# A change to a kernel

A Trainium2 kernel in Tile for eight cores. Each change is traced through the code before it is run; then its result is given, and at the end why.

## The inputs

From the reference program:

~~~python
kernel_name = 'mk_prb_d1_jaxref_r8_7d2ec1'
~~~

The reference program's inputs, by name, type and shape, before any split over the cores:

~~~text
L0_attn_x: bfloat16 [8, 512, 256]
L0_attn_Wq: bfloat16 [256, 2048]
L0_attn_Wk: bfloat16 [256, 512]
L0_attn_Wv: bfloat16 [256, 512]
L0_attn_Wo: bfloat16 [2048, 256]
L0_ffn_SU_ug: bfloat16 [256]
L0_ffn_SU_dp: bfloat16 [1024]
L0_ffn_Wscale_ug: bfloat16 [2048]
L0_ffn_Wscale_dp: bfloat16 [256]
L0_ffn_W_up: bfloat16 [1024, 256]
L0_ffn_W_gate: bfloat16 [1024, 256]
L0_ffn_W_down: bfloat16 [256, 1024]
~~~

## The kernel

This version passes the check below.

~~~python
import numpy as np
from concourse import mybir, bass
BF = mybir.dt.bfloat16
F32 = mybir.dt.float32
ACT = mybir.ActivationFunctionType
OP = mybir.AluOpType
WARM = 14
LIMIT = 2.0**100
POOL_T2 = (3, 4, 6, 8)
DVE_ADD = {1: 1, 2: 1, 3: 2, 4: 2, 5: 1, 6: 2, 7: 1}
CORES = ("core_a", "core_b", "hbm")
def input_shard_spec():
    return {
        "L0_attn_x": (CORES, None, None),
        "L0_ffn_W_up": (CORES, None),
        "L0_ffn_W_gate": (CORES, None),
        "L0_ffn_W_down": (CORES, None),
        "L0_ffn_Wscale_dp": (CORES,),
    }
def _tables():
    import ml_dtypes
    bf = ml_dtypes.bfloat16
    inv = 1.0 / 10000.0 ** (np.arange(0, 64, 2, dtype=np.float32) / 64.0)
    ang = np.arange(512, dtype=np.float32)[None, :] * inv[:, None]
    cos = np.tile(np.cos(ang), (4, 1))
    sin = np.tile(np.sin(ang), (4, 1))
    rope = np.stack([cos, sin], axis=1).astype(bf)
    h = np.array([[1.0]])
    while h.shape[0] < 128:
        h = np.block([[h, h], [h, -h]])
    rot = np.zeros((2, 2, 32, 2, 2, 32))
    for g in range(2):
        for i in range(32):
            rot[g, 1, i, g, 0, i] = -1.0
            rot[g, 0, i, g, 1, i] = 1.0
    sq = np.stack([np.eye(128), h, -h, np.triu(np.ones((128, 128))), rot.reshape(128, 128)], axis=1).astype(bf)
    return rope, sq
def kernel(tc, ins, outs):
    nc = tc.nc
    out = outs[0]
    rope_np, sq_np = _tables()
    rope_d = nc.inline_tensor(rope_np, name="rope_table")
    sq_d = nc.inline_tensor(sq_np, name="square_table")
    groups = [list(range(8))]
    flat = lambda ap: ap.rearrange("p a b -> p (a b)")
    with (
        tc.sbuf_pool(name="const", bufs=1) as cp,
        tc.sbuf_pool(name="work", bufs=2) as wp,
        tc.psum_pool(name="bank", bufs=6) as bankp,
        tc.psum_pool(name="ot", bufs=1) as otp,
        tc.psum_pool(name="acc", bufs=1) as accp,
    ):
        x_sb = cp.tile([128, 4, 256], BF, name="x_sb")
        nc.scalar.preload_act_table(ACT.Sqrt)
        for h in range(2):
            nc.sync.dma_start(
                out=x_sb[:, 2 * h : 2 * h + 2, :],
                in_=ins["L0_attn_x"][0, 256 * h : 256 * h + 256, :].rearrange("(t p) c -> p t c", p=128),
            )
        sq = cp.tile([128, 5, 128], BF, name="sq")
        nc.sync.dma_start(out=sq[:], in_=sq_d[:, :, :])
        vec = cp.tile([26, 128], BF, name="vec")
        nc.gpsimd.dma_start(out=vec[0:16, :], in_=ins["L0_ffn_Wscale_ug"].rearrange("(a b) -> a b", b=128))
        nc.gpsimd.dma_start(out=vec[16:24, :], in_=ins["L0_ffn_SU_dp"].rearrange("(a b) -> a b", b=128))
        nc.gpsimd.dma_start(out=vec[24:26, :], in_=ins["L0_ffn_SU_ug"].rearrange("(a b) -> a b", b=128))
        wdp = cp.tile([32, 1], BF, name="wdp")
        nc.gpsimd.dma_start(out=wdp[:], in_=ins["L0_ffn_Wscale_dp"].rearrange("(a b) -> a b", b=1))
        wq = cp.tile([128, 4, 2, 512], BF, name="wq")
        def load_q(p):
            nc.sync.dma_start(
                out=wq[:, p],
                in_=ins["L0_attn_Wq"][:, 512 * p : 512 * p + 512].rearrange("(k p) n -> p k n", p=128),
            )
        wk = cp.tile([128, 2, 512], BF, name="wk")
        nc.sync.dma_start(out=wk[:], in_=ins["L0_attn_Wk"].rearrange("(k p) n -> p k n", p=128))
        load_q(0)
        rope = cp.tile([128, 2, 512], BF, name="rope")
        nc.scalar.dma_start(out=rope[:], in_=rope_d[:, :, :])
        load_q(1)
        wu = cp.tile([128, 2, 256], BF, name="wu")
        nc.sync.dma_start(out=wu[:, 0, :], in_=ins["L0_ffn_W_up"][:, :])
        nc.scalar.dma_start(out=wu[:, 1, :], in_=ins["L0_ffn_W_gate"][:, :])
        wd = cp.tile([32, 1024], BF, name="wd")
        nc.sync.dma_start(out=wd[:], in_=ins["L0_ffn_W_down"][:, :])
        load_q(2)
        load_q(3)
        wv = cp.tile([128, 2, 512], BF, name="wv")
        nc.sync.dma_start(out=wv[:], in_=ins["L0_attn_Wv"].rearrange("(k p) n -> p k n", p=128))
        wo = cp.tile([128, 16, 256], BF, name="wo")
        ident, had, nhad, rot = sq[:, 0, :], sq[:, 1, :], sq[:, 2, :], sq[:, 4, :]
        v_sb = cp.tile([128, 4, 8, 65], BF, name="v_sb")
        nc.gpsimd.memset(v_sb[:, :, :, 64:65], 1.0)
        ones = cp.tile([128, 128], BF, name="ones")
        nc.gpsimd.memset(ones[:], 1.0)
        warm = cp.tile([128, 512], BF, name="warm")
        nc.vector.memset(warm[:], 0.0)
        eps = cp.tile([128, 1], F32, name="eps")
        nc.vector.memset(eps[:], 1e-5)
        bank = lambda name: bankp.tile([128, 512], F32, name=name, tag="bank")
        wps = bank("warm_ps")
        for i in range(WARM):
            nc.tensor.matmul(wps[:], lhsT=warm[:, 0:128], rhs=warm[:], start=True, stop=True)
        E = mybir.EngineType
        with tc.manual_schedule(engines={E.PE, E.Activation, E.DVE}):
            stats = cp.tile([128, 4, 6], F32, name="stats")
            mv = cp.tile([128, 4, 2], F32, name="mv")
            rstd = cp.tile([128, 4], F32, name="rstd")
            std = cp.tile([128, 4], F32, name="std")
            shift = cp.tile([128, 4], F32, name="shift")
            xn = cp.tile([128, 4, 256], BF, name="xn")
            def moments(h):
                for t in (2 * h, 2 * h + 1):
                    nc.vector.bn_stats(out=stats[:, t, :], in_=x_sb[:, t, :])
                for t in (2 * h, 2 * h + 1):
                    nc.vector.bn_aggr(out=mv[:, t, :], in_=stats[:, t, :])
                two = slice(2 * h, 2 * h + 2)
                nc.scalar.activation(std[:, two], mv[:, two, 1], ACT.Sqrt, bias=eps[:, 0:1])
            def invert(h):
                two = slice(2 * h, 2 * h + 2)
                nc.vector.reciprocal(rstd[:, two], std[:, two])
            def normalise(t):
                nc.vector.tensor_scalar(
                    xn[:, t, :], x_sb[:, t, :], mv[:, t, 0:1], rstd[:, t : t + 1], OP.subtract, OP.mult
                )
            moments(0)
            moments(1)
            invert(0)
            normalise(0)
            normalise(1)
            invert(1)
            nc.vector.scalar_tensor_tensor(
                out=shift[:, 3:4], in0=mv[:, 3:4, 0], scalar=-1.0, in1=rstd[:, 3:4], op0=OP.mult, op1=OP.mult
            )
            normalise(2)
            nc.scalar.activation(xn[:, 3, :], x_sb[:, 3, :], ACT.Identity, bias=shift[:, 3:4], scale=rstd[:, 3:4])
            xnT = cp.tile([128, 2, 512], BF, name="xnT")
            xt_ps = [
                otp.tile([128, 512], BF, name="xt_ps", tag="ot"),
                accp.tile([128, 512], BF, name="xt_ps", tag="acc"),
            ]
            for t in range(4):
                for k in range(2):
                    nc.tensor.transpose(
                        xt_ps[k][:, 128 * t : 128 * t + 128], xn[:, t, 128 * k : 128 * k + 128], ident
                    )
            wqp = cp.tile([128, 2, 4, 4, 128], BF, name="wqp")
            def regroup_q(eng, p):
                for k in range(2):
                    eng.tensor_copy(
                        wqp[:, k, p].rearrange("c r (b d) -> c r b d", b=2),
                        wq[:, p, k, :].rearrange("c (b r d) -> c r b d", b=2, r=4),
                    )
            regroup_q(nc.vector, 0)
            for p in range(2, 4):
                regroup_q(nc.gpsimd, p)
            nc.vector.tensor_copy(xnT[:, 0, :], xt_ps[0][:])
            regroup_q(nc.vector, 1)
            nc.scalar.activation(xnT[:, 1, :], xt_ps[1][:], ACT.Copy)
            vecT = cp.tile([128, 26], F32, name="vecT")
            frow = cp.tile([128, 8], F32, name="frow")
            ghalf = cp.tile([128, 8], F32, name="ghalf")
            su16 = cp.tile([128, 2], F32, name="su16")
            wT = cp.tile([128, 2, 256], BF, name="wT")
            w_mine = cp.tile([128, 512], BF, name="w_mine")
            we_mine = cp.tile([128, 8, 32], BF, name="we_mine")
            w_all = cp.tile([128, 8, 512], BF, name="w_all")
            we_all = cp.tile([128, 8, 256], BF, name="we_all")
            def prep_transposes():
                vecT_ps = accp.tile([128, 26], BF, name="vecT_ps", tag="acc")
                nc.tensor.transpose(vecT_ps[:], vec[:], sq[0:26, 0, 0:26])
                wT_ps = otp.tile([128, 2, 256], BF, name="wT_ps", tag="ot")
                for k in range(2):
                    for u in range(2):
                        nc.tensor.transpose(
                            wT_ps[:, k, 128 * u : 128 * u + 128], wu[:, u, 128 * k : 128 * k + 128], ident
                        )
                nc.scalar.activation(vecT[:], vecT_ps[:], ACT.Copy)
                nc.scalar.activation(flat(wT[:]), flat(wT_ps[:]), ACT.Copy)
                nc.vector.tensor_scalar(ghalf[:], vecT[:, 8:16], 0.5, None, OP.mult)
                nc.vector.scalar_tensor_tensor(
                    out=frow[:], in0=vecT[:, 16:24], scalar=1.0 / 32.0, in1=vecT[:, 0:8], op0=OP.mult, op1=OP.mult
                )
                nc.vector.tensor_tensor(frow[:], frow[:], ghalf[:], OP.mult)
                nc.vector.tensor_scalar(su16[:], vecT[:, 24:26], 1.0 / 16.0, None, OP.mult)
            butterfly = []
            def prep_up_gate():
                hw_ps = bank("hw_ps")[:].rearrange("p (m f) -> p m f", m=2)
                for m in range(2):
                    for k in range(2):
                        nc.tensor.matmul(
                            hw_ps[:, m, :],
                            lhsT=(nhad if m and k else had),
                            rhs=wT[:, k, :],
                            start=(k == 0),
                            stop=(k == 1),
                        )
                diag = cp.tile([32, 32], BF, name="diag")
                wdpf = cp.tile([32, 1], F32, name="wdpf")
                nc.gpsimd.tensor_copy(wdpf[:], wdp[:])
                nc.gpsimd.tensor_scalar(diag[:], sq[0:32, 0, 0:32], wdpf[:, 0:1], None, OP.mult)
                dT_ps = accp.tile([128, 8, 32], F32, name="dT_ps", tag="acc")
                for i in range(8):
                    nc.tensor.matmul(
                        dT_ps[:, i, :], lhsT=wd[:, 128 * i : 128 * i + 128], rhs=diag[:], start=True, stop=True
                    )
                for m in range(2):
                    nc.vector.tensor_scalar(
                        w_mine[:, 256 * m : 256 * m + 256], hw_ps[:, m, :], su16[:, m : m + 1], None, OP.mult
                    )
                b0 = cp.tile([128, 8, 32], F32, name="b0")
                nc.scalar.activation(flat(b0[:]), flat(dT_ps[:]), ACT.Copy)
                src = b0
                for n, st in enumerate((1, 2, 4)):
                    dst = cp.tile([128, 8, 32], BF if st == 4 else F32, name=f"b{n + 1}")
                    s = src[:].rearrange("p (a h s) c -> p a h (s c)", h=2, s=st)
                    d = dst[:].rearrange("p (a h s) c -> p a h (s c)", h=2, s=st)
                    nc.gpsimd.tensor_tensor(d[:, :, 0, :], s[:, :, 0, :], s[:, :, 1, :], OP.add)
                    nc.gpsimd.tensor_tensor(d[:, :, 1, :], s[:, :, 0, :], s[:, :, 1, :], OP.subtract)
                    src = dst
                butterfly.append(src)
            def prep_down():
                we_ps = otp.tile([128, 8, 32], F32, name="we_ps", tag="ot")
                nc.tensor.matmul(flat(we_ps[:]), lhsT=had, rhs=flat(butterfly[0][:]), start=True, stop=True)
                nc.vector.tensor_tensor(
                    we_mine[:], we_ps[:], frow[:].unsqueeze(2).to_broadcast([128, 8, 32]), OP.mult
                )
                with tc.collective(replica_groups=groups, shared_outs=[w_all[:], we_all[:]], sems=2) as cc:
                    s0, s1 = cc.sems
                    cc.remote_dma_broadcast_einops(w_all[:], w_mine[:], remote_sem=s0, repeat="R p f -> S p R f")
                    cc.remote_dma_broadcast_einops(
                        we_all[:], flat(we_mine[:]), remote_sem=s1, repeat="R p f -> S p R f"
                    )
                    nc.sync.dma_start(out=wo[:], in_=ins["L0_attn_Wo"].rearrange("(k p) n -> p k n", p=128))
                    cc.wait_inc(s0, 16, acquire=[w_all[:]])
                    cc.wait_inc(s1, 16, acquire=[we_all[:]])
            cosb = rope[:, 0:1, :].to_broadcast([128, 2, 512])
            sinb = rope[:, 1:2, :].to_broadcast([128, 2, 512])
            st = cp.tile([128, 4, 5, 512], BF, name="st")
            hT = cp.tile([128, 8, 512], BF, name="hT")
            w_v = w_all[:].rearrange("p r (m f) -> p r m f", m=2)
            class RopeUnit:
                def __init__(self, u, blocks):
                    self.u, self.blocks = u, blocks
                def project(self):
                    self.raw = wp.tile([128, 2, 512], BF, name="raw", tag="raw", bufs=3)
                    for h, (p, r) in enumerate(self.blocks):
                        ps = bank("ps")
                        for k in range(2):
                            nc.tensor.matmul(
                                ps[:],
                                lhsT=wk[:, k, 128 * p : 128 * p + 128] if r == 4 else wqp[:, k, p, r, :],
                                rhs=xnT[:, k, :],
                                start=(k == 0),
                                stop=(k == 1),
                            )
                        nc.scalar.activation(self.raw[:, h, :], ps[:], ACT.Copy)
                def scale(self):
                    self.t1 = wp.tile([128, 2, 512], BF, name="t1", tag="t1", bufs=4)
                    self.t2 = wp.tile([128, 2, 512], BF, name="t2", tag="t2", bufs=4)
                    (nc.gpsimd if self.u in POOL_T2 else nc.vector).tensor_tensor(
                        self.t2[:], self.raw[:], sinb, OP.mult
                    )
                    nc.vector.tensor_tensor(self.t1[:], self.raw[:], cosb, OP.mult)
                def join(self):
                    for h, (p, r) in enumerate(self.blocks):
                        on_dve = h >= 2 - DVE_ADD.get(self.u, 0)
                        po = bank("po")
                        if not on_dve:
                            nc.tensor.matmul(po[:], lhsT=ident, rhs=self.t1[:, h, :], start=True, stop=False)
                        nc.tensor.matmul(po[:], lhsT=rot, rhs=self.t2[:, h, :], start=on_dve, stop=True)
                        if on_dve:
                            nc.vector.tensor_tensor(st[:, p, r, :], po[:], self.t1[:, h, :], OP.add)
                        else:
                            nc.scalar.activation(st[:, p, r, :], po[:], ACT.Copy)
            def v_block(t):
                pool, tag = ((accp, "acc"), (otp, "ot"))[t % 2]
                vps = pool.tile([128, 512], F32, name="vps", tag=tag)
                for k in range(2):
                    nc.tensor.matmul(
                        vps[:],
                        lhsT=xnT[:, k, 128 * t : 128 * t + 128],
                        rhs=wv[:, k, :],
                        start=(k == 0),
                        stop=(k == 1),
                    )
                o, i = v_sb[:, t, :, 0:64], vps[:].rearrange("p (g d) -> p g d", g=8)
                if t < 2:
                    nc.scalar.activation(o, i, ACT.Copy)
                else:
                    nc.vector.tensor_copy(o, i)
            def ffn_block(i):
                halves = [None, None]
                for u in (1, 0):
                    halves[u] = bank("half")[:]
                    for m in range(2):
                        nc.tensor.matmul(
                            halves[u],
                            lhsT=w_v[:, i, m, 128 * u : 128 * u + 128],
                            rhs=xnT[:, m, :],
                            start=(m == 0),
                            stop=(m == 1),
                        )
                th = wp.tile([128, 512], F32, name="th", tag="th", bufs=3)
                nc.scalar.activation(th[:], halves[1], ACT.Tanh, scale=ghalf[:, i : i + 1])
                gt = wp.tile([128, 512], BF, name="gt", tag="gt", bufs=3)
                nc.vector.scalar_tensor_tensor(
                    out=gt[:], in0=th[:], scalar=1.0, in1=halves[1], op0=OP.add, op1=OP.mult
                )
                if i in (5, 6):
                    up = wp.tile([128, 512], BF, name="up", tag="up", bufs=2)
                    nc.scalar.activation(up[:], halves[0], ACT.Copy)
                    nc.gpsimd.tensor_tensor(hT[:, i, :], up[:], gt[:], OP.mult)
                else:
                    nc.vector.tensor_tensor(hT[:, i, :], halves[0], gt[:], OP.mult)
            order = [(p, r) for p in range(4) for r in (4, 0, 1, 2, 3)]
            units = [RopeUnit(u, order[2 * u : 2 * u + 2]) for u in range(10)]
            for n in range(12):
                if n < 10:
                    units[n].project()
                else:
                    ffn_block(n - 10)
                if n >= 2:
                    units[n - 2].join()
                if n < 10:
                    units[n].scale()
                else:
                    v_block(2 * (n - 10))
                    v_block(2 * (n - 10) + 1)
                if n == 0:
                    prep_transposes()
                if n == 1:
                    prep_up_gate()
                if n == 4:
                    prep_down()
                if n == 6:
                    nc.scalar.preload_act_table(ACT.Exp)
            we_v = we_all[:].rearrange("p r (i c) -> p r i c", i=8)
            ge_mask = sq[:, 3:4, :].to_broadcast([128, 8, 128])
            rall = cp.tile([128, 4, 4, 2, 4], F32, name="rall")
            def score_unit(t, p, kb):
                q0 = 128 * t
                pt = wp.tile([128, 2, 4, 128], BF, name="pt", tag="pt", bufs=10)
                ps = [bank("ps") for b in range(2)]
                for b in range(2):
                    nc.tensor.matmul(
                        ps[b][:].rearrange("p (r q) -> p r q", r=4),
                        lhsT=st[64 * b : 64 * b + 64, p, 4, 128 * kb : 128 * kb + 128],
                        rhs=st[64 * b : 64 * b + 64, p, 0:4, q0 : q0 + 128],
                        start=True,
                        stop=True,
                    )
                for b in range(2):
                    nc.scalar.activation(pt[:, b].rearrange("p r q -> p (r q)"), ps[b][:], ACT.Exp, scale=0.125)
                return pt
            def mask_unit(n, t, kb, pt):
                fp = pt[:].rearrange("p a r q -> p (a r) q")
                if kb == t and n % 2 and t > 0:
                    nc.vector.tensor_tensor(fp, fp, ge_mask, OP.mult)
                else:
                    sign = 1 if kb == t else -1
                    nc.gpsimd.affine_select(
                        out=fp,
                        in_=fp,
                        pattern=[[0, 8], [sign, 128]],
                        compare_op=OP.is_ge if kb == t else OP.is_gt,
                        fill=0.0,
                        base=0,
                        channel_multiplier=-sign,
                    )
            def pv_half(t, p, b, pts, on, slot=None, on_act=False):
                kbs = sorted(pts)
                pv = bank("pv")[:, 0:260].rearrange("p (r d) -> p r d", r=4)
                for r in range(4):
                    for kb in kbs:
                        nc.tensor.matmul(
                            pv[:, r, :],
                            lhsT=pts[kb][:, b if slot is None else slot, r, :],
                            rhs=v_sb[:, kb, 2 * p + b, :],
                            start=(kb == kbs[0]),
                            stop=(kb == kbs[-1]),
                        )
                rinv = rall[:, t, p, b, :]
                nc.vector.reciprocal(rinv, pv[:, :, 64])
                if on_act:
                    for r in range(4):
                        nc.scalar.activation(on[:, b, r, :], pv[:, r, 0:64], ACT.Copy, scale=rinv[:, r : r + 1])
                else:
                    nc.vector.tensor_tensor(
                        on[:, b, :, :], pv[:, :, 0:64], rinv.unsqueeze(2).to_broadcast([128, 4, 64]), OP.mult
                    )
            accs = {}
            def down(t):
                for i in range(8):
                    nc.tensor.matmul(
                        accs[t][:].rearrange("p (r c) -> p r c", r=8),
                        lhsT=hT[:, i, 128 * t : 128 * t + 128],
                        rhs=we_v[:, :, i, :],
                        start=(t > 0 and i == 0),
                        stop=False,
                    )
            def transpose_step(on, late=False, on_act=False):
                onf = on[:].rearrange("p g r d -> p (g r d)")
                if late:
                    ot_ps = bankp.tile([128, 4, 128], BF, name="ot_ps", tag="bank")
                else:
                    ot_ps = otp.tile([128, 4, 128], BF, name="ot_ps", tag="ot")
                for c in range(4):
                    nc.tensor.transpose(ot_ps[:, c, :], onf[:, 128 * c : 128 * c + 128], ident)
                oT = wp.tile([128, 4, 128], BF, name="oT", tag="oT", bufs=4)
                if on_act:
                    nc.scalar.activation(flat(oT[:]), flat(ot_ps[:]), ACT.Copy)
                else:
                    nc.vector.tensor_copy(flat(oT[:]), flat(ot_ps[:]))
                return oT
            def out_step(t, p, oT):
                for c in range(4):
                    nc.tensor.matmul(
                        accs[t][:], lhsT=oT[:, c, :], rhs=wo[:, 4 * p + c, :], start=(t == 0 and p == 0 and c == 0), stop=(p == 3 and c == 3)
                    )
            def safe_rows():
                r = rall[:].rearrange("p t a b r -> p (t a b r)")
                lo = cp.tile([128, 128], F32, name="lo")
                ok = cp.tile([128, 128], F32, name="ok")
                cnt = cp.tile([128, 1], F32, name="cnt")
                nc.vector.tensor_scalar(lo[:], r, 2.0**-100, None, OP.is_ge)
                nc.vector.scalar_tensor_tensor(
                    out=ok[:], in0=r, scalar=LIMIT, in1=lo[:], op0=OP.is_le, op1=OP.mult, accum_out=cnt[:]
                )
                flag = cp.tile([128, 1], BF, name="flag")
                nc.vector.tensor_copy(flag[:], cnt[:])
                return flag
            def judge(flags):
                tot = bank("tot")[:, 0:8]
                nc.tensor.matmul(tot, lhsT=ones[:], rhs=flags[:].rearrange("p r f -> p (r f)"), start=True, stop=True)
                low = cp.tile([1, 1], F32, name="low")
                nc.vector.tensor_reduce(out=low[:], in_=tot[0:1, :], axis=mybir.AxisListType.X, op=OP.min)
                ilow = cp.tile([1, 1], mybir.dt.int32, name="ilow")
                nc.vector.tensor_copy(ilow[:], low[:])
                return ilow
            def careful_unit(t, p, b):
                q0 = 128 * t
                kbs = list(range(max(0, t - 1), t + 1))
                nk = 128 * len(kbs)
                ps = [bank("ps")[:].rearrange("p (r k) -> p r k", r=2) for h in range(2)]
                for r in range(4):
                    nc.tensor.matmul(
                        ps[r // 2][:, r % 2, 0:nk],
                        lhsT=st[64 * b : 64 * b + 64, p, r, q0 : q0 + 128],
                        rhs=st[64 * b : 64 * b + 64, p, 4, 128 * kbs[0] : 128 * kbs[0] + nk],
                        start=True,
                        stop=True,
                    )
                sm = wp.tile([128, 4, 256], F32, name="sm", tag="sm", bufs=2)
                for h in range(2):
                    nc.vector.tensor_copy(sm[:, 2 * h : 2 * h + 2, 0:nk], ps[h][:, :, 0:nk])
                for n, kb in enumerate(kbs):
                    blk = sm[:, :, 128 * n : 128 * n + 128]
                    sign = 1 if kb == t else -1
                    nc.gpsimd.affine_select(
                        out=blk,
                        in_=blk,
                        pattern=[[0, 4], [-sign, 128]],
                        compare_op=OP.is_ge if kb == t else OP.is_gt,
                        fill=-1e38,
                        base=0,
                        channel_multiplier=sign,
                    )
                top = wp.tile([128, 4], F32, name="top", tag="top", bufs=2)
                nc.vector.tensor_reduce(out=top[:], in_=sm[:, :, 0:nk], axis=mybir.AxisListType.X, op=OP.max)
                nc.vector.tensor_scalar(top[:], top[:], -0.125, None, OP.mult)
                pq = wp.tile([128, 4, 256], BF, name="pq", tag="pq", bufs=2)
                for r in range(4):
                    nc.scalar.activation(
                        pq[:, r, 0:nk], sm[:, r, 0:nk], ACT.Exp, bias=top[:, r : r + 1], scale=0.125
                    )
                pts = {}
                for n, kb in enumerate(kbs):
                    tp = otp.tile([128, 4, 128], BF, name="tp", tag="ot")
                    for r in range(4):
                        nc.tensor.transpose(tp[:, r, :], pq[:, r, 128 * n : 128 * n + 128], ident)
                    pts[kb] = wp.tile([128, 1, 4, 128], BF, name="ptc", tag="ptc", bufs=4)
                    nc.vector.tensor_copy(pts[kb][:, 0], tp[:])
                return pts
            def careful(t):
                for p in range(4):
                    on = wp.tile([128, 2, 4, 64], BF, name="on", tag="on", bufs=4)
                    for b in range(2):
                        pv_half(t, p, b, careful_unit(t, p, b), on, 0)
                    oT = transpose_step(on)
                    oTs[4 * t + p] = oT
                    project_step(4 * t + p, False)
                finish(t)
            def finish(t, flag=None):
                q0 = 128 * t
                mine = wp.tile([128, 256], BF, name="mine", tag="mine", bufs=4)
                nc.vector.tensor_tensor(mine[:], accs[t][:], x_sb[:, t, :], OP.add)
                every = wp.tile([128, 8, 256], BF, name="every", tag="every", bufs=4)
                last = flag is not None
                flags = cp.tile([128, 8, 1], BF, name="flags") if last else None
                shared = [every[:]] + ([flags[:]] if last else [])
                with tc.collective(replica_groups=groups, shared_outs=shared, sems=len(shared)) as cc:
                    if last:
                        cc.remote_dma_broadcast_einops(
                            flags[:], flag[:], remote_sem=cc.sems[1], repeat="R p f -> S p R f"
                        )
                    cc.remote_dma_broadcast_einops(
                        every[:], mine[:], remote_sem=cc.sems[0], repeat="R p f -> S p R f"
                    )
                    cc.wait_inc(cc.sems[0], 16, acquire=[every[:]])
                    if last:
                        cc.wait_inc(cc.sems[1], 16, acquire=[flags[:]])
                nc.sync.dma_start(out=out[:, q0 : q0 + 128, :].rearrange("r p c -> p r c"), in_=every[:])
                return flags
            steps = [(t, p) for t in range(4) for p in range(4)]
            N = len(steps)
            pts, ons, oTs = {}, {}, {}
            def score_step(n):
                t, p = steps[n]
                pts[n] = {kb: score_unit(t, p, kb) for kb in range(max(0, t - 1), t + 1)}
            def value_step(m):
                ons[m] = wp.tile([128, 2, 4, 64], BF, name="on", tag="on", bufs=4)
                for b in range(2):
                    pv_half(*steps[m], b, pts[m], ons[m], on_act=(b == 0 and m >= N - 2))
                del pts[m]
            def mask_step(m):
                for kb, pt in pts[m].items():
                    mask_unit(m, steps[m][0], kb, pt)
            def project_step(m, send=True):
                t, p = steps[m]
                if p == 0:
                    accs[t] = accp.tile([128, 256], F32, name="acc", tag="acc")
                if p == (3 if t == 0 else 0):
                    down(t)
                out_step(t, p, oTs.pop(m))
                if p == 3 and t < 3 and send:
                    finish(t)
            for n in range(N + 1):
                if 3 <= n <= 7:
                    score_step(n)
                if n >= 4:
                    oTs[n - 4] = transpose_step(ons.pop(n - 4))
                if n >= 3:
                    value_step(n - 3)
                if n >= 1:
                    mask_step(n - 1)
                if 3 <= n < 6:
                    ffn_block(2 + n)
                if n >= 4:
                    project_step(n - 4)
                if n < N and not 3 <= n <= 7:
                    score_step(n)
                if n < 3:
                    ffn_block(2 + n)
            value_step(N - 2)
            oTs[N - 3] = transpose_step(ons.pop(N - 3), True)
            value_step(N - 1)
            oTs[N - 2] = transpose_step(ons.pop(N - 2), True, True)
            project_step(N - 3)
            oTs[N - 1] = transpose_step(ons.pop(N - 1), True)
            project_step(N - 2)
            flag = safe_rows()
            project_step(N - 1)
            flags = finish(3, flag)
            ilow = judge(flags)
            bad = nc.values_load(ilow[0:1, 0:1], skip_runtime_bounds_check_because="compared only")
            with tc.If(bad < 128 * 128):
                for t in range(4):
                    careful(t)
~~~

## The check

Each version is built for the chip and then run in the instruction-level simulator with its race detector on. The run must end, and the outputs must be finite and agree with the reference within bounds. A version can fail by a data race, a semaphore race, a deadlock, NaN or inf, wrong values, a read of memory that it has not written, or a refusal by the build. The simulator fills memory that was never written with NaN and refuses most reads of bytes that still belong to an earlier tile. Tile gives a tile its slot at its first write; tiles of one tag take their slots in the order in which the code first writes them, while other ready work may be reordered; a deadlock over slots is found when the kernel is built.

## Change 1, to the kernel above

~~~diff
--- before.py
+++ after.py
@@ -1,5 +1,7 @@
 import numpy as np
 from concourse import mybir, bass
+from concourse.kernels.custom_comms.operand import get_peer_info
+from concourse.libnrt import PhysicalAddress, logical_to_physical_core_id
 BF = mybir.dt.bfloat16
 F32 = mybir.dt.float32
 ACT = mybir.ActivationFunctionType
@@ -503,10 +505,37 @@
                         cc.remote_dma_broadcast_einops(
                             flags[:], flag[:], remote_sem=cc.sems[1], repeat="R p f -> S p R f"
                         )
-                    cc.remote_dma_broadcast_einops(
-                        every[:], mine[:], remote_sem=cc.sems[0], repeat="R p f -> S p R f"
-                    )
-                    cc.wait_inc(cc.sems[0], 16, acquire=[every[:]])
+                    if last:
+                        for arm in tc.SwitchCoreId([mybir.EngineType.Pool], n=256):
+                            rank = arm.logical % 8
+                            cores = [
+                                PhysicalAddress.from_phys(
+                                    logical_to_physical_core_id(arm.logical - rank + r, arm.node_id_4),
+                                    node_id=arm.node_id_4,
+                                )
+                                for r in range(8)
+                            ]
+                            routes = [get_peer_info(core, cores[0]) for core in cores]
+                            cc.remote_dma(
+                                every[:, rank, :],
+                                mine[:],
+                                remote_sem=cc.sems[0],
+                                pid=routes[rank].peer_pid,
+                                routing_id=routes[rank].peer_routing_id,
+                                dma_engine_mask=routes[rank].peer_dma_mask,
+                            )
+                            if rank == 0:
+                                cc.wait_inc(
+                                    cc.sems[0],
+                                    sum(bin(route.peer_dma_mask).count("1") for route in routes),
+                                    acquire=[every[:]],
+                                )
+                    else:
+                        cc.remote_dma_broadcast_einops(
+                            every[:], mine[:], remote_sem=cc.sems[0], repeat="R p f -> S p R f"
+                        )
+                    if not last:
+                        cc.wait_inc(cc.sems[0], 16, acquire=[every[:]])
                     if last:
                         cc.wait_inc(cc.sems[1], 16, acquire=[flags[:]])
                 nc.sync.dma_start(out=out[:, q0 : q0 + 128, :].rearrange("r p c -> p r c"), in_=every[:])
~~~

### Trace

1. The hunks in order. Hunk 1 imports `get_peer_info`, `PhysicalAddress` and `logical_to_physical_core_id`. Hunk 2, in `finish`, leaves the broadcast of `every` and its wait of 16 in place only when `last` is false. When `last` is true, a `tc.SwitchCoreId([mybir.EngineType.Pool], n=256)` has one arm per logical core. Each arm computes `rank`, builds eight core addresses and eight routes, and issues one `cc.remote_dma` from `mine[:]` to `every[:, rank, :]` on `cc.sems[0]`. Only the arm with `rank == 0` carries a `wait_inc` on that semaphore. The flags broadcast, its wait on `cc.sems[1]` and the output DMA are untouched. No tile, tag, PSUM bank or `bufs` count is altered.

2. Which calls take the new path? `finish(t)` from `project_step` runs for t = 0, 1, 2 with `flag=None`, so `last` is False and the old lines run: broadcast, then `cc.wait_inc(cc.sems[0], 16, acquire=[every[:]])`. `finish(3, flag)` runs with `last` True. The four `finish(t)` calls under `tc.If(bad < 128 * 128)` also have no flag and keep the old path. The change therefore concerns exactly one exchange, rows 384 to 511.

3. Shapes and operands of the new send. `mine` is `[128, 256]` BF and `every` is `[128, 8, 256]` BF, so `every[:, rank, :]` is `[128, 256]` BF. Both are in SBUF, both have the same dtype, and partitions come from dim 0. The largest rank is 7, so the slice stays inside the tile. The source `mine` is written just before by `nc.vector.tensor_tensor(mine[:], accs[t][:], x_sb[:, t, :], OP.add)`, so the source bytes have a writer. That closes operand legality as far as the printed lines reach.

4. Where does each send land? First trip, logical 0: `rank` is 0, `cores` lists the physical cores of logical 0 to 7, and `routes = [get_peer_info(core, cores[0]) for core in cores]`. The second argument is `cores[0]` in every entry. The send uses `routes[0]`, core 0 to itself, slice 0. Middle trip, logical 3: `rank` is 3, `arm.logical - rank + r` again spans 0 to 7, and the send uses `routes[3]`, from core 3 to `cores[0]`, slice 3. Last trip for this group, logical 7: `routes[7]`, from core 7 to `cores[0]`, slice 7. Arms 8 to 255 repeat this for other groups of eight. So the eight sends all have rank 0 as destination. No send names ranks 1 to 7. The old call used `repeat="R p f -> S p R f"`, where S indexes the destinations, and filled the tile of every core.

5. Does rank 0 wait for all of it? Its arm waits for `sum(bin(route.peer_dma_mask).count("1") for route in routes)`, one count per engine bit over all eight routes. The passing exchange waits for 16 from eight senders, which is 2 per sender; if each route's mask names two engines the new total is also 16. The mask values are left out of the printed lines. The DMA page of the Trainium skill says that on a DMA each participating engine posts its own increment after its data, so a count of engine bits is a coherent target on its face. All eight senders are counted, rank 0's send to itself included, so this wait would mean that all eight slices have landed. No early release is shown for rank 0.

6. Can rank 0's semaphore be met by other increments? `sems=len(shared)` gives 2, with `cc.sems[1]` used for flags and `cc.sems[0]` for `every`. The eight sends are the only increments of `cc.sems[0]` in this collective, and the wait needs their total. With no other contribution and no lower threshold, no ambiguous increment appears there. On ranks 1 to 7 `cc.sems[0]` receives nothing and has no wait, so nothing hangs on it. The flags wait of 16 on `cc.sems[1]` is still fed by the unchanged broadcast on every core.

7. What writes `every` on ranks 1 to 7? The only writers of this tile in `finish(3, flag)` are the `cc.remote_dma` calls, and step 4 places all of them in rank 0's SBUF. The declaration `shared_outs=shared` lists the tile but the printed lines show no fill. After the collective, every core executes `nc.sync.dma_start(out=out[:, q0 : q0 + 128, :].rearrange("r p c -> p r c"), in_=every[:])`. This line is outside the switch, with no test of rank. On core 3 it reads 128 partitions x 8 x 256 BF values, 4096 bytes per partition, none of which has been written there. Even core 3's own slice is absent, since its `mine` went to core 0.

8. Could the slot hold something from an earlier tile? The tag is `every` with `bufs=4`. t = 0, 1, 2 take three slots and t = 3 is the fourth allocation, so it has a slot of its own that no earlier `every` used. The pool `wp` stays open for the whole kernel and its tags have their own slots. The bytes on ranks 1 to 7 are therefore untouched, which under the stated simulator means NaN, and not the t = 2 rows.

9. Is the careful path able to rewrite these rows? It runs only when `bad < 128 * 128`. `flags` is still delivered to every core, and on ordinary inputs each count is 128 per partition, so each total is 16384 and the branch is not taken. `out[:, 384:512, :]` on ranks 1 to 7 keeps what step 7 copied.

10. Does an order problem come before that? On ranks 1 to 7 no write to the tile occurs, so no race can concern it. On rank 0 the writes are awaited in the Pool arm, with `acquire=[every[:]]` inside the arm, and the output DMA comes after the collective. Whether the builder accepts an acquire in only one arm, or how it lets peers know that rank 0's tile is ready, is left out of the printed lines and gives no finding.

11. Neighbours on Pool. By the final exchange the mask and FFN work on GpSimd is behind, and the arms add only DMA issues and one wait. The flags broadcast is issued before the switch and does not depend on rank 0's wait: each core sends its flag before its arm, so rank 0's stall cannot hold back the others. No cycle is seen.

12. Weighing. The certain fault on every schedule is steps 4 and 7: seven of eight cores copy a tile that nobody filled, and 128 of the 512 rows of their `out` become NaN. It would be hidden only if the check looked at core 0 alone, which the printed lines do not say; rank 0's own result appears complete. The cause is an unwritten read, but because the simulator fills such bytes with NaN and a DMA carries them out, the expected first sign is non-finite data in the output. The forecast is a failure by NaN, with an explicit unwritten-read report as the nearest alternative. The code has a full wait and correct slices for rank 0, so it looks like a real attempt to shorten the tail and not a stub.

Verdict before the run: it produces NaN or inf (chance of passing: 27 in 100).

### Result

The version read memory that it had not written, or went out of bounds.

~~~text
concourse.bass_interp.WorkerFailure: Worker process crashed during simulation: 2 (exit code 1), 3 (exit code 1), 5 (exit code 1), 6 (exit code 1), 8 (exit code 1)
Worker 2 raised RuntimeError: Attempt to read data for sbuf tensor every_1395 (id: 166) accessed memory that's uninitialized
(The other workers' errors are in this exception's `raised`, and on stderr.)
~~~

## Why change 1 failed

Another version passed the same check. Against the failing version:

~~~diff
--- before.py
+++ after.py
@@ -94,6 +94,8 @@
         nc.gpsimd.memset(v_sb[:, :, :, 64:65], 1.0)
         ones = cp.tile([128, 128], BF, name="ones")
         nc.gpsimd.memset(ones[:], 1.0)
+        last_rows = cp.tile([128, 8, 256], BF, name="last_rows")
+        nc.gpsimd.memset(last_rows[:], 0.0)
         warm = cp.tile([128, 512], BF, name="warm")
         nc.vector.memset(warm[:], 0.0)
         eps = cp.tile([128, 1], F32, name="eps")
@@ -496,8 +498,8 @@
                 q0 = 128 * t
                 mine = wp.tile([128, 256], BF, name="mine", tag="mine", bufs=4)
                 nc.vector.tensor_tensor(mine[:], accs[t][:], x_sb[:, t, :], OP.add)
-                every = wp.tile([128, 8, 256], BF, name="every", tag="every", bufs=4)
                 last = flag is not None
+                every = last_rows if last else wp.tile([128, 8, 256], BF, name="every", tag="every", bufs=4)
                 flags = cp.tile([128, 8, 1], BF, name="flags") if last else None
                 shared = [every[:]] + ([flags[:]] if last else [])
                 with tc.collective(replica_groups=groups, shared_outs=shared, sems=len(shared)) as cc:
~~~

The message names the uninitialized `every_1395`. In `finish(3, flag)` each arm issues one `cc.remote_dma` into `every[:, rank, :]`, and its route is `get_peer_info(core, cores[0])`, so all eight slices go to rank 0. On ranks 1 to 7 nothing writes the tile, yet `nc.sync.dma_start(out=out[:, q0 : q0 + 128, :]..., in_=every[:])` stands outside the switch and reads it all. Only rank 0 declares a count; the join pads the other arms up to it, so those cores go on to the read and do not hang. Workers 2, 3, 5, 6 and 8 are listed; counted from 1, likely, they are ranks 1, 2, 4, 5 and 7.

The rule, that a read needs an earlier write, comes from the check and the message. In the passing kernel the broadcast pushed to every core and `cc.wait_inc(cc.sems[0], 16, acquire=[every[:]])` held the read.

The repair's `nc.gpsimd.memset(last_rows[:], 0.0)`, with `every = last_rows if last else ...`, only silences the check: ranks 1 to 7 store zeros, and its pass means that the check likely does not compare those rows. On a chip (not run) core 0 would be complete and the others would store stale bytes in ignored rows, so likely only the checker objects.

The trace in hindsight. The cause was right; steps 4 and 7 decided it. The predicted symptom was not: step 12's "the expected first sign is non-finite data in the output" is false, and so is its claim that rows of `out` "become NaN", since the simulator stopped at the read itself, which step 12 named only as an alternative.

Step 6, "receives nothing and has no wait": the join pads those arms, and the output DMA after it waits for the largest count. Step 11, "one wait" and "rank 0's stall": by default `wait_inc` executes nothing and stalls no engine. Step 10's "awaited in the Pool arm" is false for the same reason: on rank 0 it is the output DMA after the join that waits for the count.

The counts 16, 4096 bytes and 16384 recount correctly. Step 5's mask values come from `get_peer_info` and are not in the printed lines. The repair's pass bears on step 12's doubt: the check likely ignores the other cores' rows. Step 12's "hidden only if the check looked at core 0 alone" still misses that the read itself is refused, whichever rows are compared.

To carry over. When a broadcast is replaced by sends to one core, list who writes the receive buffer on each other core, and check whether a later read of it is still run there; a zero fill makes that read legal but delivers no data.
